# A change to a kernel

A Trainium2 kernel in raw Bass. Each change is traced through the code before it is run; then its result is given, and at the end why.

## The inputs

From the reference program:

~~~python
kernel_name = 'mk_flamingo_gated_d2_seqx_r4_f0cb65'
~~~

The reference program's inputs, by name, type and shape:

~~~text
x: float32 [16, 100, 256]
ctx_1024: float32 [16, 361, 256]
mask_Bx1xSxS2_bk1: bool [16, 1, 100, 361]
g_xattn: float32 [2]
g_ffn: float32 [2]
L0_xattn_Wq: float32 [256, 256]
L0_xattn_bq: float32 [256]
L0_xattn_Wk: float32 [256, 256]
L0_xattn_bk: float32 [256]
L0_xattn_Wv: float32 [256, 256]
L0_xattn_bv: float32 [256]
L0_xattn_Wo: float32 [256, 256]
L0_xattn_bo: float32 [256]
L0_ffn_W_gate_router: float32 [256, 8]
L0_ffn_expert_bias: float32 [8]
L0_ffn_Wg: float32 [8, 256, 192]
L0_ffn_Wu: float32 [8, 256, 192]
L0_ffn_Wd: float32 [8, 192, 256]
L0_ffn_Wg_s: float32 [256, 192]
L0_ffn_Wu_s: float32 [256, 192]
L0_ffn_Wd_s: float32 [192, 256]
L1_xattn_W_q: float32 [256, 256]
L1_xattn_W_k: float32 [256, 256]
L1_xattn_W_v: float32 [256, 256]
L1_xattn_W_o: float32 [256, 256]
L1_xattn_b_o: float32 [256]
L1_ffn_gate_W: float32 [8, 256]
L1_ffn_gate_b: float32 [8]
L1_ffn_wi_W: float32 [1024, 256]
L1_ffn_wi_b: float32 [1024]
L1_ffn_wo_W: float32 [256, 1024]
L1_ffn_wo_b: float32 [256]
L1_ffn_lora_A: float32 [8, 4, 256]
L1_ffn_lora_B: float32 [8, 1024, 4]
~~~

## The kernel

This version passes the check below. Parts that the changes do not touch are left out, as marked.

~~~python
import concourse.bass as bass
from concourse import mybir
from contextlib import ExitStack
F32 = mybir.dt.float32
BF16 = mybir.dt.bfloat16
U8 = mybir.dt.uint8
U32 = mybir.dt.uint32
ALU = mybir.AluOpType
ACT = mybir.ActivationFunctionType
AX = mybir.AxisListType
B, S, S2, D, H = 16, 100, 361, 256, 16
HD = D // H
P = 128
KT = D // P
HH = H // KT
GB = 4
NG = B // GB
GT = GB * S
# ... lines 19 to 22 left out
E, F = 8, 192
FTOT = F + E * F
NFT0 = -(-F // P) + E * F // P
E1, R1, F1 = 8, 4, 1024
NFT1 = F1 // P
EPS = 1e-5
ROUTE_EPS = 1e-20
MASKED = -1e15
SCALE = float(HD) ** -0.5
KPART = [0, 0, 0, 1, 1, 2]
QPART = [0, 1, 2, 0, 1, 0]
NST = len(KPART)
# ... lines 35 to 37 left out
def build(nc, io, out):
    ctx = ExitStack()
    with ctx:
        def sb(name, shape, dt=F32):
            return ctx.enter_context(nc.sbuf_tensor(name, shape, dt))
        def sem(name):
            return ctx.enter_context(nc.semaphore(name))
        def dram(name, shape, dt):
            return nc.dram_tensor(name, shape, dt, kind="Internal").ap()
        ps = ctx.enter_context(nc.psum_tensor("ps", [P, 8, 512], F32))
        x_sb = sb("x_sb", [S, B, D])
        ident = sb("ident", [P, P])
        iota8 = sb("iota8", [S, E])
        w_attn = [{n: sb(f"w{n}{l}", [P, KT, D]) for n in "qkvo"} for l in range(2)]
        bq4 = [sb(f"bq4_{l}", [P, KT]) for l in range(2)]
        bk = [sb(f"bk_{l}", [P, KT]) for l in range(2)]
        bv_b = sb("bv_b", [S, D])
        bo_b = [sb(f"bo_b{l}", [S, D]) for l in range(2)]
        gates = sb("gates", [P, 4])
        stat = sb("stat", [S, B, 6])
        mean_var = sb("mean_var", [S, B, 2])
        var_eps = sb("var_eps", [S, B])
        rstd = sb("rstd", [S, B])
        neg_half = sb("neg_half", [S, B])
        xn = sb("xn", [S, GB, D])
        xT = sb("xT", [P, KT, B * S])
# ... lines 64 to 78 stand in the diff
        sa = [{n: sem(f"a{l}_{n}") for n in AN} for l in range(2)]
        AD = ("ctx", "kst", "mload")
        sd = [{n: [sem(f"a{l}_{n}{p}") for p in range(2)] for n in AD} for l in range(2)]
        for l in range(2):
            sd[l]["kload"] = [[sem(f"a{l}_kload{half}{p}") for p in range(2)] for half in range(2)]
        s0 = {n: sem(f"f0_{n}") for n in ("lgT", "lg_copied", "lg", "sc", "rt", "wT", "wT_copied", "w_stored", "w_bc",
                                          "g", "u", "silu", "gu", "h", "y", "y_copied", "yT", "x")}
        s1 = {n: sem(f"f1_{n}") for n in ("lgT", "lg_copied", "lg", "rt", "rT", "rT_copied", "h_ready", "h", "y",
# ... lines 87 to 108 stand in the diff
        mp = asb("mp", [H, MROWS, S], BF16)
        masku = [asb(f"masku{p}", [S, S2], U8) for p in range(2)]
        maskTu = [asb(f"maskTu{p}", [P, NKT, S], U8) for p in range(2)]
        biasq = [asb(f"biasq{p}", [S, S2], BF16) for p in range(2)]
        biasT = [asb(f"biasT{p}", [P, NKT, S], BF16) for p in range(2)]
        ident_bf = asb("ident_bf", [P, P], BF16)
        oT_sb = asb("oT_sb", [P, HQ * S])
        rec = asb("rec", [S, H])
        on = asb("on", [S, D])
# ... lines 118 to 120 left out
        Wr = asb("Wr", [P, KT, E])
        ebias = asb("ebias", [S, E])
        Wg = asb("Wg", [P, KT, FTOT])
        Wu = asb("Wu", [P, KT, FTOT])
        Wd = asb("Wd", [P, NFT0, D])
# ... lines 126 to 131 left out
        oh = asb("oh", [S, 2, B, E])
        wsel = asb("wsel", [S, B, E])
        wsum = asb("wsum", [S, B])
# ... lines 135 to 143 stand in the diff
        wib = asb("wib", [P, NFT1])
        woT = Wu[:, :, :].rearrange("p k f -> p (k f)")[:, 0:NFT1 * D].rearrange("p (t n) -> p t n", t=NFT1)
        wob = asb("wob", [P, KT])
        BT = asb("BT", [E1 * R1, F1])
# ... lines 148 to 152 left out
        def tile_rows0(i):
            return F - P if i == 1 else P
        def scaled(i):
# ... lines 156 to 172 stand in the diff
                    sp.wait_ge(a["v_ready"], START + 2 * (n - 1))
                    sp.sem_inc(s_held, 1)
                    if l == 0:
                        sp.wait_ge(a["biasT"], START + n - 1)
# ... lines 177 to 190 left out
            def stack_load(l, n, p, idx, half, fresh):
# ... lines 192 to 195 left out
                if not fresh:
                    sp.wait_ge(a["sT"], START + NKT * NHG * (n - 2) + NKT * NHG // 2 * (half + 1))
                    sp.sem_inc(s_held, 1)
                c = slice(half * HH * S2, (half + 1) * HH * S2)
                sp.dma_start(KS[p][0:SROWS, c],
                             scr_k[p].rearrange("j k (d h) n -> (j k d) (h n)", h=H)[:, c]).then_inc(d["kload"][half][p], 16)
# ... lines 202 to 214 stand in the diff
                    stack_load(l, b + 2, u, i + 1, 0, False)
                if has_ctx:
                    ctx_load(l, b + 3, 1 - u, False)
                if has_k:
                    stack_load(l, b + 2, u, i + 1, 1, False)
            def attn(l):
# ... lines 221 to 240 stand in the diff
            sp.wait_ge(s0["w_stored"], START + 16)
            with sp.Fori(0, NG) as g:
                sp.wait_ge(s0["h"], START + scaled(NFT0 - 1) * g)
                sp.sem_inc(s_held, 1)
                sp.dma_start(wbc[:, :, :], scr_w[:, bass.ds(g * GT, GT)].partition_broadcast(P)).then_inc(s0["w_bc"], 16)
            attn(1)
            with sp.Fori(0, NG) as g:
                sp.wait_ge(s1["x"], START + GB * (g + 1))
                sp.sem_inc(s_held, 1)
                sp.dma_start(out[bass.ds(g * GB, GB)].rearrange("b s d -> s b d"),
                             x_sb[:, bass.ds(g * GB, GB), :]).then_inc(s_out, 16)
            sp.wait_ge(s_out, 16 * NG)
        @block.gpsimd
        def _(pool):
# ... lines 255 to 266 stand in the diff
                pool.sem_inc(s_held, 1)
                if not fresh:
                    pool.wait_ge(a["max"], START + H * (n - 1))
                    pool.sem_inc(s_held, 1)
                nc.gpsimd.tensor_scalar(biasq[p][:, :], masku[p][:, :], MASKED, None, ALU.mult).then_inc(a["bias"], 1)
            def biasT_(n, p, fresh):
                a, d = sa[0], sd[0]
                if not fresh:
                    pool.wait_ge(a["sT"], START + 3 * NHG * (n - 1))
                    pool.sem_inc(s_held, 1)
                nc.gpsimd.tensor_scalar(biasT[p][:, :, :], maskTu[p][:, :, :], MASKED, None, ALU.mult).then_inc(a["biasT"], 1)
            def k3(l, n):
                a = sa[l]
# ... lines 280 to 291 stand in the diff
                        k3(l, n)
                        if l == 0:
                            bias(n, u, i + 1, False)
# ... lines 295 to 301 stand in the diff
                    pool.wait_ge(s0["gu"], START + NFT0 * g + i + 1)
                    pool.wait_ge(s0["y"], START + NFT0 * g + i - 1)
                    e = (i - 2) * P // F
# ... lines 305 to 309 left out
                    else:
                        half = F * (e + 1) - (i - 2) * P
                        nc.gpsimd.tensor_tensor(hh[i % 2][0:half, :], gu[i % 2][0:half, :], wbc[0:half, e, :],
                                                ALU.mult).then_inc(s0["h"], 1)
# ... lines 314 to 332 stand in the diff
            act.dma_start(gates[:, 0:2], io["g_xattn"].partition_broadcast(P)).then_inc(s_const, 16)
            act.dma_start(gates[:, 2:4], io["g_ffn"].partition_broadcast(P)).then_inc(s_const, 16)
            act.dma_start(iota8[:, :], io["iota8"].partition_broadcast(S)).then_inc(s_const, 16)
# ... lines 336 to 383 stand in the diff
                    act.wait_ge(d["kst"][stored[0]], 16 * NST * stored[1])
                act.wait_ge(a["k_ready"], START + KT * n + m + 1)
                nc.scalar.activation(kp[:, 0, m, :], ps[:, 4 + m, 0:S2], ACT.Identity, bias=bk[l][:, m:m + 1]).then_inc(a["k1"], 1)
            def k_second(l, n):
                a = sa[l]
                act.wait_ge(a["k_rest1"], START + KT * (n + 1))
                nc.scalar.activation(kp[:, 1, :, :], kr[:, :, :], ACT.Copy).then_inc(a["k2"], 1)
            def v_copy(l, n, p, part):
                a = sa[l]
                act.wait_ge(a["v_ready"], START + 2 * n + part + 1)
                if part == 0:
                    nc.scalar.activation(V1[p][:, 0:2, :, 0:HD],
                                         ps[:, 4, :].rearrange("p (t h e) -> p t h e", t=2, h=H), ACT.Copy).then_inc(a["v_copied"], 1)
                else:
                    nc.scalar.activation(V1[p][0:KROWS[2], 2, :, 0:HD],
                                         ps[0:KROWS[2], 5, 0:D].rearrange("p (h e) -> p h e", h=H), ACT.Copy).then_inc(a["v_copied"], 1)
# ... lines 400 to 420 left out
            def step(l, b, u, i, has_o, has_k, has_b):
# ... lines 422 to 429 left out
                if has_k:
# ... lines 431 to 449 stand in the diff
                step(l, 0, 0, 0, False, True, True)
                step(l, 1, 1, 0, True, True, True)
                with act.Fori(1, B // 2 - 1) as i:
# ... lines 453 to 456 left out
                copy_o(l, B - 1)
# ... lines 458 to 464 stand in the diff
            nc.scalar.activation(wT[:, :].rearrange("e (g n) -> e g n", g=NG), ps[0:E, 0:NG, 0:GT], ACT.Copy).then_inc(s0["wT_copied"], 1)
            with act.Fori(0, NG) as g:
                for i in range(NFT0):
                    rows = tile_rows0(i)
                    act.wait_ge(s0["g"], START + NFT0 * g + i + 1)
                    act.wait_ge(s0["gu"], START + NFT0 * g + max(i - 1, 0))
# ... lines 471 to 482 stand in the diff
                for i in range(NFT1):
                    act.wait_ge(s1["h_ready"], START + NFT1 * g + i + 1)
                    act.wait_ge(s1["y"], START + NFT1 * g + i + 1)
                    nc.scalar.activation(hh[i % 2][:, :], ps[:, i % 2, 0:GT], ACT.Relu, bias=wib[:, i:i + 1]).then_inc(s1["h"], 1)
                act.wait_ge(s1["y"], START + NFT1 * (g + 1) + 2)
                for k in range(KT):
                    nc.scalar.activation(yT[:, k, :], ps[:, 4 + k, 0:GT], ACT.Identity,
# ... lines 490 to 536 stand in the diff
                for t in range(B):
# ... lines 538 to 549 left out
            def route():
                r = s0["rt"]
                sh = [S, B, E]
# ... lines 553 to 583 left out
            def k_rest(l, n, m):
                a = sa[l]
                if m == 0:
                    dve.wait_ge(a["k3"], START + n)
                dve.wait_ge(a["k1"], START + KT * n + m + 1)
                nc.vector.scalar_tensor_tensor(kr[:, m, :], ps[:, 4 + m, 0:S2], bk[l][:, m:m + 1], kp[:, 0, m, :],
                                               ALU.add, ALU.subtract).then_inc(a["k_rest1"], 1)
# ... lines 591 to 629 left out
            def add_attention(l, b):
                a = sa[l]
                dve.wait_ge(a["wo"], START + b + 1)
                nc.vector.tensor_tensor(xb[:, :], ps[0:S, 7, D:2 * D], bo_b[l][:, :], ALU.add).then_inc(a["addb"], 1)
                dve.wait_ge(a["addb"], START + b + 1)
# ... lines 635 to 641 stand in the diff
                    divide(l, b - 1)
                if has_k:
                    k_rest(l, b + 2, 1)
# ... lines 645 to 650 left out
                if has_o:
                    stats(p, b - 1, sa[l]["x"], b)
                if has_b:
                    maxima(l, b + 1, 1 - u, 12, H)
# ... lines 655 to 666 stand in the diff
                    for u in range(2):
                        step(l, 2 * i + u, u, i, True, True, True)
                for b in (B - 2, B - 1):
# ... lines 670 to 687 stand in the diff
                    b = g * GB + t
                    dve.wait_ge(s["yT"], START + KT * g + t // 2 + 1)
                    nc.vector.scalar_tensor_tensor(x_sb[:, b, :], ps[0:S, 6 + t // 2, (t % 2) * D:(t % 2 + 1) * D],
                                                   gates[0:S, 2 + l:3 + l], x_sb[:, b, :],
# ... lines 692 to 698 stand in the diff
                    dve.wait_ge(s0["silu"], START + NFT0 * g + i + 1)
# ... lines 700 to 703 left out
                    else:
                        dve.wait_ge(s0["h"], START + scaled(NFT0 - 1) * g + scaled(max(i - 2, 1)))
                        dst = gu[i % 2]
# ... lines 707 to 752 stand in the diff
                    pe.wait_ge(d["ctx"][p], (48 if l == 0 else 16) * (idx + 1))
                if not isinstance(n, int) or n >= 2:
                    pe.wait_ge(a["v_copied"], START + 2 * (n - 2) + m + 1)
                elif n == 1:
                    pe.wait_ge(a["k_rest1"], START + m + 1)
                for k in range(KT):
                    x = mm(ps[:, 4 + m, 0:S2], w_attn[l]["k"][:, k, m * P:(m + 1) * P], cT[p][:, k, :],
                           start=k == 0, stop=k == KT - 1)
                x.then_inc(a["k_ready"], 1)
            def project_v(l, n, p, part, last_k):
                a = sa[l]
                pe.wait_ge(a["k_rest1"], START + KT * last_k + part + 1)
                for t in ((0, 1), (2,))[part]:
                    dst = ps[0:KROWS[t], 4 + t // 2, (t % 2) * D:(t % 2 + 1) * D]
                    for k in range(KT):
                        x = mm(dst, cT[p][:, k, t * P:t * P + KROWS[t]], w_attn[l]["v"][:, k, :],
                               start=k == 0, stop=k == KT - 1)
                x.then_inc(a["v_ready"], 1)
# ... lines 771 to 827 left out
            def step(l, b, u, i, has_o, has_k, has_b):
# ... lines 829 to 837 left out
                for hg in range(NHG):
# ... lines 839 to 846 left out
                    if hg == 0 and has_o:
                        turn_on(l, b - 1)
                    if hg > 0:
# ... lines 850 to 876 stand in the diff
                    for u in range(2):
# ... lines 878 to 883 left out
            def turn_y(s, g, copies):
                pe.wait_ge(s["y_copied"], START + copies * (g + 1))
                pe.wait_ge(s["x"], START + GB * g)
                for t in range(GB):
                    for k in range(KT):
                        x = nc.tensor.transpose(ps[0:S, 6 + t // 2, (t % 2) * D + k * P:(t % 2) * D + (k + 1) * P],
# ... lines 890 to 902 stand in the diff
            x.then_inc(s0["lg"], 1)
# ... lines 904 to 933 left out
            with pe.Fori(0, NG) as g:
# ... lines 935 to 937 left out
                        down0(i - 2, g)
# ... lines 939 to 949 stand in the diff
                if b % HH == HH - 1:
                    x.then_inc(s1["lg"], 1)
            pe.wait_ge(s1["rt"], START + 6)
# ... lines 953 to 982 left out
def kernel(**inputs):
# ... lines 984 to 1009 left out
    arrays, io = {}, {}
    for n, v in lay.items():
        v = np.ascontiguousarray(v)
        arrays[f"in_{n}"] = v
        io[n] = nc.dram_tensor(f"in_{n}", v.shape, mybir.dt.from_np(v.dtype), kind="ExternalInput").ap()
# ... lines 1015 to 1018 left out
~~~

## The check

Each version is built for the chip and then run in the instruction-level simulator with its race detector on. The run must end, and the outputs must be finite and agree with the reference within bounds. A version can fail by a data race, a semaphore race, a deadlock, NaN or inf, wrong values, a read of memory that it has not written, or a refusal by the build. The simulator fills memory that was never written with NaN and refuses most reads of bytes that still belong to an earlier tile.

## Change 1, to the kernel above

~~~diff
--- before.py
+++ after.py
@@ -64,15 +64,19 @@
         scr_q = dram("scr_q", [B, NST, KT, P, S], BF16)
         scr_k = dram("scr_k", [2, NST, KT, P, S2], BF16)
         scr_w = dram("scr_w", [E, B * S], F32)
+        s_ident = sem("ident_loaded")
+        s_bias = sem("key_query_bias_loaded")
         s_const = sem("const_loaded")
         s_x = [sem(f"x_loaded{g}") for g in range(NG)]
-        s_wa = [sem(f"attn_weights{l}") for l in range(2)]
+        s_wa = [{n: sem(f"attn{l}_w{n}") for n in "kqvo"} for l in range(2)]
+        s_wq = [sem(f"wq_scaled{l}") for l in range(2)]
         s_wf = [sem(f"ffn_weights{l}") for l in range(2)]
         s_setup = sem("setup_vec")
         s_gates = sem("gates_ready")
-        NORMS = ["q0", "f0", "q1", "f1"]
-        sn = {p: {n: sem(f"{p}_{n}") for n in ("stat", "mv", "veps", "rstd", "xn", "xnT", "xT")} for p in NORMS}
-        sq = [{n: sem(f"q{l}_{n}") for n in ("ready", "f32", "split", "stored")} for l in range(2)]
+        Q0, F0, Q1, F1N = range(4)
+        sn = {n: sem(f"norm_{n}") for n in ("stat", "mv", "veps", "rstd", "xn", "xnT", "xT0", "xT1")}
+        sq = [{n: sem(f"q_{n}{u}") for n in ("ready", "q1", "rest1", "q2", "q3", "stored")} for u in range(2)]
+        JQ = NG // 2
         AN = ("k_ready", "k1", "k_rest1", "k2", "k3", "v_ready", "v_copied", "bias", "biasT", "s_ready", "max",
               "mT", "msplit", "sT", "exp", "pv", "o_copied", "oT", "rec", "on", "onv", "onT", "onT_copied", "wo",
               "addb", "x")
@@ -87,22 +91,26 @@
                                           "y_copied", "yT", "x")}
         s_out = sem("out_stored")
         GA = E1 * R1 + E1
+        PARTS_REST = 5 * KT * S2 // 2 + 5 * KT * GT - KT * B * S - 3 * KT * GT
         with ExitStack() as parts:
             def psb(name, shape, dt=F32):
                 return parts.enter_context(nc.sbuf_tensor(name, shape, dt))
             kp = psb("kp", [P, 3, KT, S2], BF16)
             kr = psb("kr", [P, KT, S2])
-            qp = psb("qp", [P, 3, KT, GT], BF16)
+            qr = [psb(f"qr{u}", [P, KT, GT]) for u in range(2)]
+            qp = [psb(f"qp{u}", [P, 3, KT, GT], BF16) for u in range(2)]
         lgT = ctx.enter_context(nc.sbuf_tensor("lgT", [GA, B * S], F32))
         wrT = ctx.enter_context(nc.sbuf_tensor("wrT", [E1 * R1, B * S], F32))
+        gu = [ctx.enter_context(nc.sbuf_tensor(f"gu{p}", [P, GT], F32)) for p in range(2)]
+        hh = [ctx.enter_context(nc.sbuf_tensor(f"hh{p}", [P, GT], F32)) for p in range(2)]
+        yT = ctx.enter_context(nc.sbuf_tensor("yT", [P, KT, GT], F32))
+        parts_rest = ctx.enter_context(nc.sbuf_tensor("parts_rest", [P, PARTS_REST], F32))
         wT, rT = wrT[0:E, :], wrT[:, :]
         def asb(name, shape, dt=F32):
             return ctx.enter_context(nc.sbuf_tensor(name, shape, dt))
         cT = [asb(f"cT{p}", [P, KT, S2]) for p in range(2)]
         KS = [asb(f"KS{p}", [KSROWS, H * S2 + NKT * P - S2], BF16) for p in range(2)]
         QS = [asb(f"QS{p}", [KSROWS, H, S], BF16) for p in range(2)]
-        qf = asb("qf", [P, KT, GT])
-        qr = asb("qr", [P, KT, GT])
         V1 = [asb(f"V1_{p}", [P, NKT, H, HD + 1]) for p in range(2)]
         prob = asb("prob", [P, NKT, NHG, HQ * S])[:, :, :, :]
         mx = asb("mx", [S, H])
@@ -135,9 +143,6 @@
         wrec = asb("wrec", [S, B])
         wtok = asb("wtok", [S, B, E])
         sg = [asb(f"sg{p}", [P, GT]) for p in range(2)]
-        gu = [qr[:, p, :] for p in range(2)]
-        hh = [qf[:, p, :] for p in range(2)]
-        yT = asb("yT", [P, KT, GT])
         WgA = asb("WgA", [P, KT, GA])
         gb_b = asb("gb_b", [S, E1])
         wiT = Wg[:, :, 0:F1]
@@ -156,17 +161,14 @@
             return sum(1 + (t * P // F != (t * P + P - 1) // F) for t in range(i - 1))
         def tile_col0(i):
             return i * P if i < 2 else F + (i - 2) * P
-        NCONST = 16 * 12
+        NCONST = 16 * 9
         NSETUP = 8
         s_held = sem("held_waits")
         START = 1
-        COUNTED = [v for d in (*sn.values(), *sq, *sa, s0, s1) for v in d.values()]
+        COUNTED = [v for d in (sn, *sq, sa[0], s0, sa[1], s1) for v in d.values()]
         block = ctx.enter_context(nc.Block())
         @block.sync
         def _(sp):
-            for g in range(NG):
-                sp.dma_start(x_sb[:, g * GB:(g + 1) * GB, :],
-                             io["x"][g * GB:(g + 1) * GB].rearrange("b s d -> s b d")).then_inc(s_x[g], 16)
             def ctx_load(l, n, p, fresh):
                 a, d = sa[l], sd[l]
                 if not fresh:
@@ -202,13 +204,34 @@
                 c = slice(half * HH * S, (half + 1) * HH * S)
                 sp.dma_start(QS[p][0:SROWS].rearrange("r h n -> r (h n)")[:, c],
                              scr_q[n].rearrange("j k (d h) n -> (j k d) (h n)", h=H)[:, c]).then_inc(d["kload"][half][p], 16)
-            def q_store(l, g):
-                sp.wait_ge(sq[l]["split"], START + 4 * (g + 1))
+            def q_store(l, g, u, j):
+                q = sq[u]
+                sp.wait_ge(q["q3"], START + l * JQ + j + 1)
                 sp.sem_inc(s_held, 1)
-                for j in range(NST):
+                for r in range(NST):
                     for k in range(KT):
-                        sp.dma_start(scr_q[bass.ds(g * GB, GB), j, k].rearrange("b p n -> p b n"),
-                                     qp[:, QPART[j], k, :].rearrange("p (b n) -> p b n", b=GB)).then_inc(sq[l]["stored"], 16)
+                        sp.dma_start(scr_q[bass.ds(g * GB, GB), r, k].rearrange("b p n -> p b n"),
+                                     qp[u][:, QPART[r], k, :].rearrange("p (b n) -> p b n", b=GB)).then_inc(q["stored"], 16)
+            def x_load():
+                for g in range(NG):
+                    sp.dma_start(x_sb[:, g * GB:(g + 1) * GB, :],
+                                 io["x"][g * GB:(g + 1) * GB].rearrange("b s d -> s b d")).then_inc(s_x[g], 16)
+            def later_weights():
+                sp.dma_start(Wr[:, :, :], io["L0_ffn_W_gate_router"].rearrange("(k p) e -> p k e", p=P)).then_inc(s_wf[0], 16)
+                for w, sh, ro in ((Wg, "L0_ffn_Wg_s", "L0_ffn_Wg"), (Wu, "L0_ffn_Wu_s", "L0_ffn_Wu")):
+                    sp.dma_start(w[:, :, 0:F], io[sh].rearrange("(k p) f -> p k f", p=P)).then_inc(s_wf[0], 16)
+                    for k in range(KT):
+                        sp.dma_start(w[:, k, F:FTOT].rearrange("p (e f) -> p e f", e=E),
+                                     io[ro][:, k * P:(k + 1) * P].rearrange("e p f -> p e f")).then_inc(s_wf[0], 16)
+                sp.dma_start(Wd[:, 0, :], io["L0_ffn_Wd_s"][0:P]).then_inc(s_wf[0], 16)
+                sp.dma_start(Wd[0:F - P, 1, :], io["L0_ffn_Wd_s"][P:F]).then_inc(s_wf[0], 16)
+                sp.dma_start(Wd[:, 2:, :], io["L0_ffn_Wd"].rearrange("e f d -> (e f) d").rearrange("(t p) d -> p t d", p=P)).then_inc(s_wf[0], 16)
+                for n in "kqvo":
+                    sp.dma_start(w_attn[1][n][:, :, :], io[f"L1_xattn_W_{n}"].rearrange("(k p) n -> p k n", p=P)).then_inc(s_wa[1][n], 16)
+                sp.dma_start(WgA[:, :, 0:E1 * R1], io["loraAT"].rearrange("(k p) n -> p k n", p=P)).then_inc(s_wf[1], 16)
+                sp.dma_start(WgA[:, :, E1 * R1:GA], io["gateT"].rearrange("(k p) n -> p k n", p=P)).then_inc(s_wf[1], 16)
+                sp.dma_start(wib[:, :], io["L1_ffn_wi_b"]).then_inc(s_wf[1], 16)
+                sp.dma_start(BT[:, :], io["loraBT"]).then_inc(s_wf[1], 16)
             def step(l, b, u, i, has_ctx, has_k):
                 if has_k:
                     k_store(l, b + 2, u, i + 1)
@@ -221,20 +244,32 @@
                 if l == 1:
                     sp.wait_ge(sa[0]["x"], START + B)
                 ctx_load(l, 0, 0, True)
+                if l == 0:
+                    x_load()
                 ctx_load(l, 1, 1, True)
-                with sp.Fori(0, NG) as g:
-                    q_store(l, g)
-                sp.wait_ge(sq[l]["stored"], START + 16 * NST * KT * NG)
+                if l == 0:
+                    sp.wait_ge(s_setup, NSETUP)
                 for n in range(2):
                     k_store(l, n, n, 0)
+                q_store(l, 0, 0, 0)
+                sp.wait_ge(sq[0]["stored"], START + 16 * NST * KT * (l * JQ + 1))
+                for n in range(2):
                     for half in range(2):
                         stack_load(l, n, n, 0, half, True)
+                q_store(l, 1, 1, 0)
+                with sp.Fori(1, NG // 2) as j:
+                    for u in range(2):
+                        q_store(l, 2 * j + u, u, j)
+                for u in range(2):
+                    sp.wait_ge(sq[u]["stored"], START + 16 * NST * KT * JQ * (l + 1))
                 ctx_load(l, 2, 0, False)
                 with sp.Fori(0, B // 2 - 2) as i:
                     for u in range(2):
                         step(l, 2 * i + u, u, i, True, True)
                 for b in range(B - 4, B - 2):
                     step(l, b, b % 2, b // 2, b + 3 < B, True)
+                if l == 0:
+                    later_weights()
             attn(0)
             sp.wait_ge(s0["wT_copied"], START + 1)
             sp.dma_start(scr_w, wT[:, :]).then_inc(s0["w_stored"], 16)
@@ -255,12 +290,15 @@
             nc.gpsimd.memset(neg_half[:, :], -0.5).then_inc(s_setup, 1)
             for c in COUNTED:
                 pool.sem_inc(c, START)
+            for p in range(2):
+                nc.gpsimd.memset(KS[p][:, :], 1.0).then_inc(s_setup, 1)
+                nc.gpsimd.memset(V1[p][:, :, :, :], 1.0).then_inc(s_setup, 1)
+            pool.wait_ge(s_setup, NSETUP)
             def norm(p):
-                pool.wait_ge(sn[p]["mv"], START + B)
-                nc.gpsimd.tensor_scalar(var_eps[:, :], mean_var[:, :, 1], EPS, None, ALU.add).then_inc(sn[p]["veps"], 1)
-                pool.wait_ge(sn[p]["veps"], START + 1)
-                pool.wait_ge(s_setup, NSETUP)
-                nc.gpsimd.tensor_tensor(rstd[:, :], var_eps[:, :], neg_half[:, :], ALU.pow).then_inc(sn[p]["rstd"], 1)
+                pool.wait_ge(sn["mv"], START + B * (p + 1))
+                nc.gpsimd.tensor_scalar(var_eps[:, :], mean_var[:, :, 1], EPS, None, ALU.add).then_inc(sn["veps"], 1)
+                pool.wait_ge(sn["veps"], START + p + 1)
+                nc.gpsimd.tensor_tensor(rstd[:, :], var_eps[:, :], neg_half[:, :], ALU.pow).then_inc(sn["rstd"], 1)
             def bias(n, p, idx, fresh):
                 a, d = sa[0], sd[0]
                 pool.wait_ge(d["ctx"][p], 48 * (idx + 1))
@@ -280,12 +318,20 @@
                 pool.wait_ge(a["k2"], START + n + 1)
                 nc.gpsimd.tensor_tensor(kp[:, 2, :, :], kr[:, :, :], kp[:, 1, :, :], ALU.subtract).then_inc(a["k3"], 1)
             def attn(l):
-                norm(NORMS[2 * l])
-                for n in range(2):
-                    if l == 0:
-                        bias(n, n, 0, True)
-                        biasT_(n, n, True)
-                    k3(l, n)
+                k3(l, 0)
+                norm(2 * l)
+                k3(l, 1)
+                if l == 0:
+                    bias(0, 0, 0, True)
+                with pool.Fori(0, NG // 2) as j:
+                    for u in range(2):
+                        q = sq[u]
+                        pool.wait_ge(q["q2"], START + l * JQ + j + 1)
+                        nc.gpsimd.tensor_tensor(qp[u][:, 2, :, :], qr[u][:, :, :], qp[u][:, 1, :, :], ALU.subtract).then_inc(q["q3"], 1)
+                if l == 0:
+                    biasT_(0, 0, True)
+                    bias(1, 1, 0, True)
+                    biasT_(1, 1, True)
                 with pool.Fori(0, B // 2 - 1) as i:
                     for u in range(2):
                         n = 2 * i + u + 2
@@ -295,7 +341,7 @@
                             biasT_(n, u, False)
             attn(0)
             pool.wait_ge(sa[0]["x"], START + B)
-            norm("f0")
+            norm(F0)
             with pool.Fori(0, NG) as g:
                 pool.wait_ge(s0["w_bc"], START + 16 * (g + 1))
                 for i in range(2, NFT0):
@@ -314,19 +360,19 @@
                         pool.wait_ge(s0["h"], START + own + 1)
                         nc.gpsimd.tensor_tensor(hh[i % 2][half:P, :], gu[i % 2][half:P, :], wbc[half:P, e + 1, :],
                                                 ALU.mult).then_inc(s0["h"], 1)
-            pool.wait_ge(s0["x"], START + B)
             attn(1)
             pool.wait_ge(sa[1]["x"], START + B)
-            norm("f1")
+            norm(F1N)
         @block.scalar
         def _(act):
-            act.dma_start(ident[:, :], io["ident"]).then_inc(s_const, 16)
-            act.dma_start(w_attn[0]["k"][:, :, :], io["L0_xattn_Wk"].rearrange("(k p) n -> p k n", p=P)).then_inc(s_wa[0], 16)
-            act.dma_start(w_attn[0]["q"][:, :, :], io["L0_xattn_Wq"].rearrange("(k p) n -> p k n", p=P)).then_inc(s_wa[0], 16)
-            act.dma_start(bq4[0][:, :], io["L0_xattn_bq"]).then_inc(s_const, 16)
-            act.dma_start(bk[0][:, :], io["L0_xattn_bk"]).then_inc(s_const, 16)
-            act.dma_start(w_attn[0]["v"][:, :, :], io["L0_xattn_Wv"].rearrange("(k p) n -> p k n", p=P)).then_inc(s_wa[0], 16)
-            act.dma_start(w_attn[0]["o"][:, :, :], io["L0_xattn_Wo"].rearrange("(k p) n -> p k n", p=P)).then_inc(s_wa[0], 16)
+            w0 = [w_attn[0][n] for n in "kqvo"]
+            act.dma_start(w0[0][:, :, :], io["L0_xattn_Wk"].rearrange("(k p) n -> p k n", p=P)).then_inc(s_wa[0]["k"], 16)
+            act.dma_start(bk[0][:, :], io["L0_xattn_bk"]).then_inc(s_bias, 16)
+            act.dma_start(bq4[0][:, :], io["L0_xattn_bq"]).then_inc(s_bias, 16)
+            act.dma_start(ident[:, :], io["ident"]).then_inc(s_ident, 16)
+            act.dma_start(w0[1][:, :, :], io["L0_xattn_Wq"].rearrange("(k p) n -> p k n", p=P)).then_inc(s_wa[0]["q"], 16)
+            act.dma_start(w0[2][:, :, :], io["L0_xattn_Wv"].rearrange("(k p) n -> p k n", p=P)).then_inc(s_wa[0]["v"], 16)
+            act.dma_start(w0[3][:, :, :], io["L0_xattn_Wo"].rearrange("(k p) n -> p k n", p=P)).then_inc(s_wa[0]["o"], 16)
             act.dma_start(bv_b[:, :], io["L0_xattn_bv"].partition_broadcast(S)).then_inc(s_const, 16)
             act.dma_start(bo_b[0][:, :], io["L0_xattn_bo"].partition_broadcast(S)).then_inc(s_const, 16)
             act.dma_start(bo_b[1][:, :], io["L1_xattn_b_o"].partition_broadcast(S)).then_inc(s_const, 16)
@@ -336,48 +382,35 @@
             act.dma_start(ebias[:, :], io["L0_ffn_expert_bias"].partition_broadcast(S)).then_inc(s_const, 16)
             act.dma_start(gb_b[:, :], io["L1_ffn_gate_b"].partition_broadcast(S)).then_inc(s_const, 16)
             act.dma_start(wob[:, :], io["L1_ffn_wo_b"]).then_inc(s_const, 16)
-            act.dma_start(Wr[:, :, :], io["L0_ffn_W_gate_router"].rearrange("(k p) e -> p k e", p=P)).then_inc(s_wf[0], 16)
-            for w, sh, ro in ((Wg, "L0_ffn_Wg_s", "L0_ffn_Wg"), (Wu, "L0_ffn_Wu_s", "L0_ffn_Wu")):
-                act.dma_start(w[:, :, 0:F], io[sh].rearrange("(k p) f -> p k f", p=P)).then_inc(s_wf[0], 16)
-                for k in range(KT):
-                    act.dma_start(w[:, k, F:FTOT].rearrange("p (e f) -> p e f", e=E),
-                                  io[ro][:, k * P:(k + 1) * P].rearrange("e p f -> p e f")).then_inc(s_wf[0], 16)
-            act.dma_start(Wd[:, 0, :], io["L0_ffn_Wd_s"][0:P]).then_inc(s_wf[0], 16)
-            act.dma_start(Wd[0:F - P, 1, :], io["L0_ffn_Wd_s"][P:F]).then_inc(s_wf[0], 16)
-            act.dma_start(Wd[:, 2:, :], io["L0_ffn_Wd"].rearrange("e f d -> (e f) d").rearrange("(t p) d -> p t d", p=P)).then_inc(s_wf[0], 16)
-            for n, key in (("k", "W_k"), ("q", "W_q"), ("v", "W_v"), ("o", "W_o")):
-                act.dma_start(w_attn[1][n][:, :, :], io[f"L1_xattn_{key}"].rearrange("(k p) n -> p k n", p=P)).then_inc(s_wa[1], 16)
-            act.dma_start(WgA[:, :, 0:E1 * R1], io["loraAT"].rearrange("(k p) n -> p k n", p=P)).then_inc(s_wf[1], 16)
-            act.dma_start(WgA[:, :, E1 * R1:GA], io["gateT"].rearrange("(k p) n -> p k n", p=P)).then_inc(s_wf[1], 16)
-            act.dma_start(wib[:, :], io["L1_ffn_wi_b"]).then_inc(s_wf[1], 16)
-            act.dma_start(BT[:, :], io["loraBT"]).then_inc(s_wf[1], 16)
-            act.wait_ge(s_const, NCONST)
-            nc.scalar.activation(gates[:, :], gates[:, :], ACT.Tanh).then_inc(s_gates, 1)
-            nc.scalar.activation(bq4[0][:, :], bq4[0][:, :], ACT.Copy, scale=SCALE).then_inc(s_gates, 1)
-            nc.scalar.activation(ident_bf[:, :], ident[:, :], ACT.Copy).then_inc(s_gates, 1)
-            act.wait_ge(s_setup, NSETUP)
-            act.wait_ge(s_gates, 3)
-            def norm(p, more):
+            act.wait_ge(s_bias, 32)
+            def norm(p):
                 with act.Fori(0, NG // 2) as j:
                     for u in range(2):
                         g = 2 * j + u
-                        act.wait_ge(sn[p]["xnT"], START + GB * (g + 1))
+                        act.wait_ge(sn["xnT"], START + GB + B * p + GB * (g + 1))
                         nc.scalar.activation(xT[:, :, bass.ds(g * GT, GT)], ps[:, 2 * u:2 * u + KT, 0:GT],
-                                             ACT.Copy).then_inc(sn[p]["xT"], 1)
-                        more(g, u)
-            def copy_q(l):
-                def run(g, u):
-                    act.wait_ge(sq[l]["split"], START + 4 * g)
-                    for k in range(KT):
-                        act.wait_ge(sq[l]["ready"], START + KT * g + k + 1)
-                        nc.scalar.activation(qf[:, k, :], ps[:, 4 + k, 0:GT], ACT.Identity, scale=SCALE,
-                                             bias=bq4[l][:, k:k + 1]).then_inc(sq[l]["f32"], 1)
-                return run
+                                             ACT.Copy).then_inc(sn[f"xT{u}"], 1)
+            def scale_q(l):
+                act.wait_ge(s_wa[l]["q"], 16)
+                nc.scalar.activation(w_attn[l]["q"][:, :, :], w_attn[l]["q"][:, :, :], ACT.Copy, scale=SCALE).then_inc(s_wq[l], 1)
+                if l == 0:
+                    nc.scalar.activation(bq4[0][:, :], bq4[0][:, :], ACT.Copy, scale=SCALE).then_inc(s_wq[l], 1)
+                    act.wait_ge(s_wq[l], 2)
+            def split_q(l):
+                with act.Fori(0, NG // 2) as j:
+                    for u in range(2):
+                        q = sq[u]
+                        act.wait_ge(q["stored"], START + 16 * NST * KT * (l * JQ + j))
+                        for m in range(KT):
+                            act.wait_ge(q["ready"], START + KT * (l * JQ + j) + m + 1)
+                            nc.scalar.activation(qp[u][:, 0, m, :], ps[:, 2 * u + m, 0:GT], ACT.Identity,
+                                                 bias=bq4[l][:, m:m + 1]).then_inc(q["q1"], 1)
+                        act.wait_ge(q["rest1"], START + KT * (l * JQ + j + 1))
+                        nc.scalar.activation(qp[u][:, 1, :, :], qr[u][:, :, :], ACT.Copy).then_inc(q["q2"], 1)
             def copy_logits(s, n):
-                def run(g, u):
+                for g in range(NG):
                     act.wait_ge(s["lgT"], START + g + 1)
-                    nc.scalar.activation(lgT[0:n, bass.ds(g * GT, GT)], ps[0:n, 4 + u, 0:GT], ACT.Copy).then_inc(s["lg_copied"], 1)
-                return run
+                    nc.scalar.activation(lgT[0:n, g * GT:(g + 1) * GT], ps[0:n, 4 + g, 0:GT], ACT.Copy).then_inc(s["lg_copied"], 1)
             def k_first(l, n, m, stored):
                 a, d = sa[l], sd[l]
                 if m == 0 and stored is not None:
@@ -431,19 +464,30 @@
                     k_second(l, b + 2)
                 exps(l, b, 1)
                 if has_b:
-                    v_copy(l, b + 1, 1 - u, 0)
+                    for part in range(2):
+                        v_copy(l, b + 1, 1 - u, part)
                 exps(l, b, 2)
-                if has_b:
-                    v_copy(l, b + 1, 1 - u, 1)
                 exps(l, b, 3)
                 if has_b:
                     max_load(l, b + 1, 1 - u)
             def attn(l):
-                norm(NORMS[2 * l], copy_q(l))
-                for n in range(2):
-                    for m in range(KT):
-                        k_first(l, n, m, (0, 1) if n else None)
-                    k_second(l, n)
+                if l == 1:
+                    act.wait_ge(s0["w_stored"], START + 16)
+                for m in range(KT):
+                    k_first(l, 0, m, None)
+                scale_q(l)
+                k_second(l, 0)
+                norm(2 * l)
+                for m in range(KT):
+                    k_first(l, 1, m, (0, 1))
+                k_second(l, 1)
+                split_q(l)
+                if l == 0:
+                    act.wait_ge(s_ident, 16)
+                    nc.scalar.activation(ident_bf[:, :], ident[:, :], ACT.Copy).then_inc(s_gates, 1)
+                    act.wait_ge(s_const, NCONST)
+                    nc.scalar.activation(gates[:, :], gates[:, :], ACT.Tanh).then_inc(s_gates, 1)
+                    act.wait_ge(s_setup, NSETUP)
                 for part in range(2):
                     v_copy(l, 0, 0, part)
                 max_load(l, 0, 0)
@@ -458,7 +502,8 @@
                 copy_on(l, B - 1)
             attn(0)
             act.wait_ge(sa[0]["x"], START + B)
-            norm("f0", copy_logits(s0, E))
+            norm(F0)
+            copy_logits(s0, E)
             act.wait_ge(s0["lg"], START + 1)
             nc.scalar.activation(sc[:, :, :], ps[0:S, 6, 0:B * E], ACT.Sigmoid).then_inc(s0["sc"], 1)
             act.wait_ge(s0["wT"], START + 1)
@@ -471,12 +516,12 @@
                     nc.scalar.activation(sg[i % 2][0:rows, :], ps[0:rows, i % 2, 0:GT], ACT.Silu).then_inc(s0["silu"], 1)
                 act.wait_ge(s0["y"], START + NFT0 * (g + 1))
                 nc.scalar.activation(yT[:, :, :], ps[:, 4:4 + KT, 0:GT], ACT.Copy).then_inc(s0["y_copied"], 1)
-            act.wait_ge(s0["x"], START + B)
             act.dma_start(wiT[:, :, :], io["wiT"].rearrange("(k p) n -> p k n", p=P)).then_inc(s_wf[1], 16)
             act.dma_start(woT[:, :, :], io["woT"].rearrange("(t p) n -> p t n", p=P)).then_inc(s_wf[1], 16)
             attn(1)
             act.wait_ge(sa[1]["x"], START + B)
-            norm("f1", copy_logits(s1, GA))
+            norm(F1N)
+            copy_logits(s1, GA)
             act.wait_ge(s1["rT"], START + 1)
             nc.scalar.activation(rT[:, :].rearrange("e (g n) -> e g n", g=NG), ps[0:E1 * R1, 0:NG, 0:GT], ACT.Copy).then_inc(s1["rT_copied"], 1)
             with act.Fori(0, NG) as g:
@@ -490,47 +535,34 @@
                                          bias=wob[:, k:k + 1]).then_inc(s1["y_copied"], 1)
         @block.vector
         def _(dve):
-            for p in range(2):
-                nc.vector.memset(KS[p][:, :], 1.0).then_inc(s_setup, 1)
-                nc.vector.memset(V1[p][:, :, :, :], 1.0).then_inc(s_setup, 1)
             nc.vector.memset(bq4[1][:, :], 0.0).then_inc(s_setup, 1)
             nc.vector.memset(bk[1][:, :], 0.0).then_inc(s_setup, 1)
             nc.vector.memset(ps[:, 6, :], 0.0).then_inc(s_setup, 1)
             def stats(p, b, done, count):
-                n = sn[p]
                 dve.wait_ge(done, START + count)
                 dve.sem_inc(s_held, 1)
-                nc.vector.bn_stats(stat[:, b, :], x_sb[:, b, :]).then_inc(n["stat"], 1)
+                nc.vector.bn_stats(stat[:, b, :], x_sb[:, b, :]).then_inc(sn["stat"], 1)
             def stats_end(p):
-                n = sn[p]
-                dve.wait_ge(n["stat"], START + B)
+                dve.wait_ge(sn["stat"], START + B * (p + 1))
                 for b in range(B):
-                    nc.vector.bn_aggr(mean_var[:, b, :], stat[:, b, :]).then_inc(n["mv"], 1)
-            def norm(p, more):
-                n = sn[p]
-                dve.wait_ge(n["rstd"], START + 1)
+                    nc.vector.bn_aggr(mean_var[:, b, :], stat[:, b, :]).then_inc(sn["mv"], 1)
+            def norm(p):
+                dve.wait_ge(sn["rstd"], START + p + 1)
+                with dve.Fori(0, NG) as g:
+                    for t in range(GB):
+                        b = g * GB + t
+                        dve.wait_ge(sn["xnT"], START + B * p + b + 1)
+                        nc.vector.tensor_scalar(xn[:, t, :], x_sb[:, b, :], mean_var[:, bass.ds(b, 1), 0], rstd[:, bass.ds(b, 1)],
+                                                ALU.subtract, ALU.mult).then_inc(sn["xn"], 1)
+            def split_q(l):
                 with dve.Fori(0, NG // 2) as j:
                     for u in range(2):
-                        g = 2 * j + u
-                        dve.wait_ge(n["xnT"], START + GB * g)
-                        for t in range(GB):
-                            b = g * GB + t
-                            nc.vector.tensor_scalar(xn[:, t, :], x_sb[:, b, :], mean_var[:, bass.ds(b, 1), 0], rstd[:, bass.ds(b, 1)],
-                                                    ALU.subtract, ALU.mult).then_inc(n["xn"], 1)
-                        more(g, u)
-            def split_q(l):
-                def run(g, u):
-                    q = sq[l]
-                    dve.wait_ge(q["f32"], START + KT * (g + 1))
-                    dve.wait_ge(q["stored"], START + 16 * NST * KT * g)
-                    nc.vector.tensor_copy(qp[:, 0, :, :], qf[:, :, :]).then_inc(q["split"], 1)
-                    dve.wait_ge(q["split"], START + 4 * g + 1)
-                    nc.vector.tensor_tensor(qr[:, :, :], qf[:, :, :], qp[:, 0, :, :], ALU.subtract).then_inc(q["split"], 1)
-                    dve.wait_ge(q["split"], START + 4 * g + 2)
-                    nc.vector.tensor_copy(qp[:, 1, :, :], qr[:, :, :]).then_inc(q["split"], 1)
-                    dve.wait_ge(q["split"], START + 4 * g + 3)
-                    nc.vector.tensor_tensor(qp[:, 2, :, :], qr[:, :, :], qp[:, 1, :, :], ALU.subtract).then_inc(q["split"], 1)
-                return run
+                        q = sq[u]
+                        dve.wait_ge(q["q3"], START + l * JQ + j)
+                        for m in range(KT):
+                            dve.wait_ge(q["q1"], START + KT * (l * JQ + j) + m + 1)
+                            nc.vector.scalar_tensor_tensor(qr[u][:, m, :], ps[:, 2 * u + m, 0:GT], bq4[l][:, m:m + 1], qp[u][:, 0, m, :],
+                                                           ALU.add, ALU.subtract).then_inc(q["rest1"], 1)
             def pick(r, n):
                 sh = [S, B, E]
                 dve.wait_ge(r, START + 1)
@@ -635,7 +667,7 @@
                 nc.vector.scalar_tensor_tensor(x_sb[:, b, :], xb[:, :], gates[0:S, l:l + 1], x_sb[:, b, :],
                                                ALU.mult, ALU.add).then_inc(a["x"], 1)
             def step(l, b, u, i, has_o, has_k, has_b):
-                p = NORMS[2 * l + 1]
+                p = 2 * l + 1
                 if has_k:
                     k_rest(l, b + 2, 0)
                 if has_o:
@@ -655,12 +687,17 @@
                 if has_b:
                     split_max(l, b + 1, (u, i + 1))
             def attn(l):
-                norm(NORMS[2 * l], split_q(l))
-                for n in range(2):
-                    for m in range(KT):
-                        k_rest(l, n, m)
+                for m in range(KT):
+                    k_rest(l, 0, m)
+                norm(2 * l)
+                for m in range(KT):
+                    k_rest(l, 1, m)
+                split_q(l)
                 maxima(l, 0, 0, 0, H)
                 split_max(l, 0, None)
+                if l == 0:
+                    dve.wait_ge(s_const, NCONST)
+                    dve.wait_ge(s_gates, 2)
                 step(l, 0, 0, 0, False, True, True)
                 step(l, 1, 1, 0, True, True, True)
                 with dve.Fori(1, B // 2 - 1) as i:
@@ -670,18 +707,16 @@
                     step(l, b, b % 2, b // 2, True, False, b + 1 < B)
                 divide(l, B - 1)
                 add_attention(l, B - 1)
-                stats(NORMS[2 * l + 1], B - 1, sa[l]["x"], B)
-                stats_end(NORMS[2 * l + 1])
-            dve.wait_ge(s_const, NCONST)
+                stats(2 * l + 1, B - 1, sa[l]["x"], B)
+                stats_end(2 * l + 1)
             for g in range(NG):
                 dve.wait_ge(s_x[g], 16)
                 for t in range(GB):
-                    x = nc.vector.bn_stats(stat[:, g * GB + t, :], x_sb[:, g * GB + t, :]).then_inc(sn["q0"]["stat"], 1)
-            stats_end("q0")
-            dve.wait_ge(s_gates, 3)
+                    x = nc.vector.bn_stats(stat[:, g * GB + t, :], x_sb[:, g * GB + t, :]).then_inc(sn["stat"], 1)
+            stats_end(Q0)
             attn(0)
             dve.wait_ge(sa[0]["x"], START + B)
-            norm("f0", lambda g, u: None)
+            norm(F0)
             route()
             def residual(s, l, g):
                 for t in range(GB):
@@ -692,7 +727,7 @@
                                                    ALU.mult, ALU.add).then_inc(s["x"], 1)
                 if l == 0:
                     for t in range(GB):
-                        stats("q1", g * GB + t, s["x"], g * GB + t + 1)
+                        stats(Q1, g * GB + t, s["x"], g * GB + t + 1)
             with dve.Fori(0, NG) as g:
                 for i in range(NFT0):
                     rows = tile_rows0(i)
@@ -707,46 +742,47 @@
                     nc.vector.tensor_tensor(dst[0:rows, :], ps[0:rows, 2 + i % 2, 0:GT], sg[i % 2][0:rows, :],
                                             ALU.mult).then_inc(s0["gu"], 1)
                 residual(s0, 0, g)
-            stats_end("q1")
+            stats_end(Q1)
             dve.wait_ge(s0["x"], START + B)
             attn(1)
             dve.wait_ge(sa[1]["x"], START + B)
-            norm("f1", lambda g, u: None)
+            norm(F1N)
             choose()
             with dve.Fori(0, NG) as g:
                 residual(s1, 1, g)
         @block.tensor
         def _(pe):
             mm = nc.tensor.matmul
-            def norm(p, more):
-                n = sn[p]
+            def norm(p):
+                if p == Q0:
+                    pe.sem_inc(sn["xnT"], GB)
                 with pe.Fori(0, NG // 2) as j:
                     for u in range(2):
                         g = 2 * j + u
-                        pe.wait_ge(n["xT"], START + g)
+                        pe.wait_ge(sn[f"xT{u}"], START + JQ * p + j)
                         for t in range(GB):
-                            pe.wait_ge(n["xn"], START + GB * g + t + 1)
+                            pe.wait_ge(sn["xn"], START + B * p + GB * g + t + 1)
                             for k in range(KT):
                                 x = nc.tensor.transpose(ps[:, 2 * u + k, t * S:(t + 1) * S], xn[:, t, k * P:(k + 1) * P], ident[0:S, 0:S])
-                            x.then_inc(n["xnT"], 1)
-                        pe.wait_ge(n["xT"], START + g + 1)
-                        more(g, u)
+                            x.then_inc(sn["xnT"], 1)
+            def normed(p):
+                for u in range(2):
+                    pe.wait_ge(sn[f"xT{u}"], START + JQ * (p + 1))
             def project_q(l):
-                def run(g, u):
-                    pe.wait_ge(sq[l]["f32"], START + KT * g)
-                    for m in range(KT):
-                        for k in range(KT):
-                            x = mm(ps[:, 4 + m, 0:GT], w_attn[l]["q"][:, k, m * P:(m + 1) * P], xT[:, k, bass.ds(g * GT, GT)],
-                                   start=k == 0, stop=k == KT - 1)
-                        x.then_inc(sq[l]["ready"], 1)
-                return run
+                with pe.Fori(0, NG // 2) as j:
+                    for u in range(2):
+                        q = sq[u]
+                        pe.wait_ge(q["rest1"], START + KT * (l * JQ + j))
+                        for m in range(KT):
+                            for k in range(KT):
+                                x = mm(ps[:, 2 * u + m, 0:GT], w_attn[l]["q"][:, k, m * P:(m + 1) * P],
+                                       xT[:, k, bass.ds((2 * j + u) * GT, GT)], start=k == 0, stop=k == KT - 1)
+                            x.then_inc(q["ready"], 1)
             def logits(s, w, n):
-                def run(g, u):
-                    pe.wait_ge(s["lg_copied"], START + g)
+                for g in range(NG):
                     for k in range(KT):
-                        x = mm(ps[0:n, 4 + u, 0:GT], w[:, k, :], xT[:, k, bass.ds(g * GT, GT)], start=k == 0, stop=k == KT - 1)
+                        x = mm(ps[0:n, 4 + g, 0:GT], w[:, k, :], xT[:, k, g * GT:(g + 1) * GT], start=k == 0, stop=k == KT - 1)
                     x.then_inc(s["lgT"], 1)
-                return run
             def project_k(l, n, p, idx, m):
                 a, d = sa[l], sd[l]
                 if m == 0:
@@ -850,27 +886,38 @@
                         weigh(l, b, u, hg - 1)
                     if hg == 1 and has_o:
                         project_o(l, b - 1)
-                    if hg in (1, 2) and has_b:
-                        project_v(l, b + 1, 1 - u, hg - 1, b + 2 if has_k else B - 1)
+                    if hg == 1 and has_b:
+                        for part in range(2):
+                            project_v(l, b + 1, 1 - u, part, b + 2 if has_k else B - 1)
                 weigh(l, b, u, NHG - 1)
                 if has_b:
                     turn_max(l, b + 1, b)
             def attn(l):
-                pe.wait_ge(s_wa[l], 16 * 4)
-                norm(NORMS[2 * l], project_q(l))
-                pe.wait_ge(sq[l]["f32"], START + KT * NG)
+                pe.wait_ge(s_wa[l]["k"], 16)
+                for m in range(KT):
+                    project_k(l, 0, 0, 0, m)
+                norm(2 * l)
+                for m in range(KT):
+                    project_k(l, 1, 1, 0, m)
+                pe.wait_ge(s_wq[l], 1)
+                normed(2 * l)
+                project_q(l)
+                pe.wait_ge(s_wa[l]["v"], 16)
+                pe.wait_ge(s_wa[l]["o"], 16)
+                for part in range(2):
+                    project_v(l, 0, 0, part, 1)
+                for u in range(2):
+                    pe.wait_ge(sq[u]["rest1"], START + KT * JQ * (l + 1))
                 pe.sem_inc(sa[l]["exp"], 2)
                 pe.sem_inc(sa[l]["pv"], NHG)
-                for n in range(2):
-                    for m in range(KT):
-                        project_k(l, n, n, 0, m)
-                for part in range(2):
-                    project_v(l, 0, 0, part, 1)
                 for half in range(2):
                     pe.wait_ge(sd[l]["kload"][half][0], 32)
                 for h in range(H):
                     score(l, 0, 0, h)
                 turn_max(l, 0, None)
+                if l == 0:
+                    pe.wait_ge(s_setup, NSETUP)
+                    pe.wait_ge(s_gates, 1)
                 step(l, 0, 0, 0, False, True, True)
                 step(l, 1, 1, 0, True, True, True)
                 with pe.Fori(1, B // 2 - 1) as i:
@@ -890,13 +937,13 @@
                                                 yT[:, k, t * S:(t + 1) * S], ident[:, :])
                     if t % 2:
                         x.then_inc(s["yT"], 1)
-            pe.wait_ge(s_const, NCONST)
-            pe.wait_ge(s_setup, NSETUP)
-            pe.wait_ge(s_gates, 3)
+            pe.wait_ge(s_ident, 16)
             attn(0)
             pe.wait_ge(sa[0]["x"], START + B)
             pe.wait_ge(s_wf[0], 16 * 10)
-            norm("f0", logits(s0, Wr, E))
+            norm(F0)
+            normed(F0)
+            logits(s0, Wr, E)
             pe.wait_ge(s0["lg_copied"], START + NG)
             for b in range(B):
                 x = nc.tensor.transpose(ps[0:S, 6, b * E:(b + 1) * E], lgT[0:E, b * S:(b + 1) * S], ident[0:E, 0:E])
@@ -939,11 +986,12 @@
                 down0(NFT0 - 2, g)
                 down0(NFT0 - 1, g)
                 turn_y(s0, g, 1)
-            pe.wait_ge(s0["x"], START + B)
             attn(1)
             pe.wait_ge(sa[1]["x"], START + B)
             pe.wait_ge(s_wf[1], 16 * 6)
-            norm("f1", logits(s1, WgA, GA))
+            norm(F1N)
+            normed(F1N)
+            logits(s1, WgA, GA)
             pe.wait_ge(s1["lg_copied"], START + NG)
             for b in range(B):
                 x = nc.tensor.transpose(ps[0:S, 6 + b // HH, (b % HH) * GA:(b % HH + 1) * GA], lgT[:, b * S:(b + 1) * S], ident[0:GA, 0:GA])
~~~

### Trace

1. Hunks in order.
- Semaphores: adds `s_ident`, `s_bias`, per-letter `s_wa`, `s_wq`. One `sn` set serves all four norms; `sq` is per parity u.
- Parts region: `qr`, `qp` are doubled. `gu`, `hh`, `yT`, `parts_rest` now lie over them.
- `NCONST` becomes 144.
- Sync: x load, q stores, K stores and late weights are reordered.
- Pool: takes over the `KS`/`V1` memsets and `q3`, and starts attention with `k3`.
- Scalar: K first, then `scale_q`, `norm`, `split_q`. Logits are static, in banks 4 to 7. Both V copies follow `exps(l, b, 1)`.
- Vector: one norm counter, new `split_q`, later const waits.
- Tensor: `project_k` for n=0 comes before `norm`; Q uses banks 2u+m; both V parts are at hg 1. The early `s_const`, `s_setup`, `s_gates` waits are replaced by `s_ident`.

2. Do the two layouts of the parts region end together?
- Old names: kp 4332, kr 2888, qr 2×3200, qp 2×4800, total 23220 B.
- New names: lgT 6400, wrT 6400, gu 3200, hh 3200, yT 3200, total 22400 B. `PARTS_REST` = 1805+4000-3200-2400 = 205 words = 820 B, which gives 23220.
- The byte sums agree. Allocation rounding is not printed.

3. Aliased lifetimes.
- Layer 1 `kr` covers the start of `wrT`. Scalar waits `s0["w_stored"]` at 17 before `k_first`, and `kr` follows `k1`.
- `kp` over `lgT` follows `k_ready`, which Tensor raises after its lgT transposes.
- `qp` over gu/hh/yT follows `ready`, behind the norm, which needs every `x` and so every read of yT. Layer 0 q stores are waited in full by Sync before `ctx_load(l, 2, 0, False)`.
- All are ordered.

4. Counts.
- `s_const`: 12 loads minus ident, bq, bk = 9. `s_bias` = 32.
- Setup: Pool 1+4, Vector 3 = 8.
- `s_wf[0]`: 1+3+3+3 = 10. `s_wf[1]`: 4 on Sync and 2 on Scalar = 6.
- Layer 1 key `L1_xattn_W_{n}` matches the old names.

5. `xn` slots.
- Tensor adds 4 to `xnT`. Vector's wait for global token G is START+G+1. The transpose of token G-4 brings the count to START+4+(G-4)+1, the same.
- G=0 waits for 2 (1+4 present), G=17 for START+18, G=63 for START+64.
- `xT0`/`xT1` rise by 2 per norm, and the waits are START+2p+j. Closed by `pe.wait_ge(sn[f"xT{u}"], START + JQ * p + j)`.

6. Q split.
- Scalar overwrites `qp[u]` after `stored` START+192(2l+j). Vector overwrites `qr[u]` after `q3` START+2l+j. Pool's third part follows `q2`.
- Banks 2u+m are rewritten after `rest1` START+2(2l+j). For j=0 `normed` guards the norm's evacuation.
- Scaling moved into Wq and bq, once per layer; the wait on `s_wq` at 1 can be met only by the first of Scalar's in-order increments. bq4[1] is zero.
- The arithmetic is unchanged.

7. Can the reordered start deadlock?
- Sync's `k_store(0)` needs `k3(0)`, which Pool issues before `norm(0)`. `k_first(1)` needs that store. `k3(1)` precedes the Q loop, and `q_store(0)` needs q3 of j=0.
- No cycle appears.

8. Moved reads.
- bk[0] in `k_rest` follows `k1`, after `act.wait_ge(s_bias, 32)`. KS loads follow Sync's setup wait, and V1 copies follow Scalar's.
- `ident_bf` is waited after `score` and `turn_max` of b=0. Their bodies are left out, so whether they read it is not shown. `maxima` takes the parity p, which fits Vector reading `biasq` itself.

9. Both V parts at hg 1.
- Part 1 waits for `k_rest1` of b+2, m=1. Scalar's `k_second` before `exps(l, b, 1)` needs the same value, so that projection is issued no later than the weigh at hg 2. Its exact place is left out.
- The V1 overwrite follows `v_ready`, behind the earlier weigh on the in-order Tensor queue.

10. Removed `s0["x"]` waits.
- The wiT/woT loads follow `s0["y"]` START+NFT0·NG, after all gate/up matmuls. Banks 4 and 5 were evacuated before the last `turn_y`. Banks 0 to 3, 6 and 7 are written only after the norm or later.
- Logits use four banks, one each, and bank 6 transposes follow `lg_copied`.

11. Who orders the START increments before the first counted waits?
- Pool does `pool.sem_inc(c, START)` on each semaphore in `COUNTED`, with `k_ready` and `k1` far down the list.
- In the old code Tensor's `norm` waited `xT` at START and then for `xn`, behind Pool's `rstd`, before any `k_ready` increment.
- Now Tensor waits only `s_ident`, `s_wa[0]["k"]` and `d["ctx"][0]`, all DMA semaphores. `project_k` with n=0 takes neither branch (`n >= 2`, `elif n == 1`).
- So it may issue `k_ready` +1 for m=0 and +1 for m=1 with no relation to Pool.

12. Following that to Scalar.
- It has waited only `s_bias`, then `act.wait_ge(a["k_ready"], START + KT * n + m + 1)`, which is 2 for m=0.
- The value 2 can come from Pool's 1 plus Tensor's m=0, or from Tensor's m=0 plus m=1 while Pool's is still to come. Two different sets of increments meet one wait.
- Nothing between m=0 and m=1 holds Tensor: n=0 has no `k_rest1` wait.
- The data is right either way, since bank 4 is complete in both cases, but this is the ambiguity that the check names.

13. Is `k1` alike? Scalar's m=1 wait is 3, which needs all three increments and so orders Pool's `k_ready` START. That does not order Pool's later increment of `k1`. Vector's m=0 wait for `k1` is 2, met by START plus m=0 or by m=0 plus m=1. Vector's earlier `stat` wait is a full count of 17, which proves only the start of Pool's list. The same ambiguity stands.

14. Weighing. Buffers, banks and values close as far as printed. The remaining risks are hidden `ident_bf` reads and allocation rounding. The firm finding is the loss of order between Pool's START increments and Tensor's first `k_ready` increments. It is met at the first K projection, ahead of everything else. The forecast is a semaphore race, with doubt only about how strictly the detector judges a wait whose data is safe in either case.

Verdict before the run: it fails with a semaphore race (chance of passing: 40 in 100).

### Result

The version failed with a semaphore race.

~~~text
SemaphoreRace: Activation (I-1067) waits for semaphore $141 a0_k_ready >= 2, which can be met by Pool (I-695) (incremented it to 1), PE (I-4240) (incremented it to 2) and also by PE (I-4240) (incremented it to 2), PE (I-4242) (incremented it to 3): on hardware the wait may pass after either.
~~~

## Trying a fix

Steps 11 to 13 found it. I-695 is Pool's START; I-4240 and I-4242 are Tensor's m=0 and m=1. Tensor needs Pool's START on `k_ready` first; waiting for Pool's whole list gives it. Its last semaphore, `s1["x"]`, supplies that, also covering `k1` and the `xnT` addition of 4.

~~~diff
--- before.py
+++ after.py
@@ -939,4 +939,5 @@
                         x.then_inc(s["yT"], 1)
             pe.wait_ge(s_ident, 16)
+            pe.wait_ge(s1["x"], START)
             attn(0)
             pe.wait_ge(sa[0]["x"], START + B)
~~~

Only Pool can bring `s1["x"]` to 1 this early, and its other START increments precede that one. `k_ready`, then `k1` and `k_rest1`, now follow the list, while Vector's early `stat` and `mv` waits need full counts. Pool reaches the increments without waiting on Tensor, so no cycle is added. Rounding of the aliased region and faults in left-out readers remain the risks. Chance of passing: 75 in 100.

The patched version failed with a data race.

~~~text
RaceCondition: Single-core race (core 0)
WRITE(qp1) without proper synchronization with prior op READ(cT0) which is PE instruction #57, but this WRITE is only synchronized with PE instructions through #48.
Prior Instruction I-4362 :  PE Matmult wait:S[a0_k_rest1]>=4 out=[dt.float32@ps_set+2048:[[4096, 128], [1, 256]]] in=[dt.float32@wv0_set:[[512, 128], [1, 256]], dt.float32@cT0_set:[[722, 128], [1, 128]]] start_tensor_calc=True stop_tensor_calc=False tile_size=(128, 128) tile_position=(0, 0) 
Current Instruction I-803 :  PL TensorTensor wait:S[q_q21]>=R[Pool_tmp_798] out=[dt.bfloat16@qp1_set+1600:[[2400, 128], [1, 800]]] in=[dt.float32@qr1_set:[[800, 128], [1, 800]], dt.bfloat16@qp1_set+800:[[2400, 128], [1, 800]]] op=AluOpType.subtract  update:S[q_q31]++1
~~~

### A second try, on top of the first

The run passed the semaphore race; an aliasing fault that it hid now shows. Pool's I-803, waiting for `q_q21`, writes the third part of `qp1` (offset 1600, 800 elements), while Tensor's earlier I-4362, waiting for `k_rest1` at 4, reads `cT0`. They should be separate buffers. Step 2 compared unrounded bytes. If every tensor rounds to 32 B, likely from the overlap, `kp` 4332 takes 4352 and `kr` 2888 takes 2912; with 6400 and 9600 the old layout ends at 23264. The new one takes 22400, then 820 rounded to 832, ending at 23232. `cT0` then starts under the last 32 B of `qp1`. The change's `PARTS_REST` line sets this. A wait would leave live bytes shared. Eight more words make 852 B, rounded to 864, and end at 23264.

~~~diff
--- before.py
+++ after.py
@@ -92,5 +92,5 @@
         s_out = sem("out_stored")
         GA = E1 * R1 + E1
-        PARTS_REST = 5 * KT * S2 // 2 + 5 * KT * GT - KT * B * S - 3 * KT * GT
+        PARTS_REST = 5 * KT * S2 // 2 + 5 * KT * GT - KT * B * S - 3 * KT * GT + 8
         with ExitStack() as parts:
             def psb(name, shape, dt=F32):
~~~

With rounding to 32 B both layouts end at 23264, so `qp1` no longer reaches `cT0`. Rounding to 64 B would also close, both ending at 23296; 16 B would give no overlap and contradicts the message. The cost is 32 B or 64 B per partition, and the free space is not printed. The other risk is a further ordering fault behind this one, above all a left-out reader of `ident_bf` or of the aliased buffers. Chance of passing: 80 in 100.

The patched version passed the check.

The run confirms that both faults are gone; the patched version was not run on a chip. The first patch only settles an ambiguity that the check reports and that, by the code, a chip would not be harmed by; the second removes an overlap that a chip would meet. Given up are Tensor's start before Pool's list ends, and 32 or 64 B of space. No run tested the eight words alone. `k1` and `xnT` needed no cover: `k3` and `rstd` already put Vector's waits behind Pool's STARTs. In the first forecast, `mv` is not Vector's wait: `pool.wait_ge(sn["mv"]`. In the second try, "A wait would leave live bytes shared" is too strong. By the printed lines Pool could wait for both `v_ready` increments of n=0 before its first third part: `project_q` needs no third part, and Sync reloads `cT0` only after all Q stores. That wait was not run. The rounding unit is inferred.

## Why change 1 failed

For a wait for at least a count, an increment left out of the count is safe if it is ordered after the wait or after the increments that were counted. The message states the ambiguity. Before the change Tensor's `norm` came first and stood behind Pool's `rstd`, so behind the whole list.

By the code a chip would not be harmed by this wait: a missing START only makes it pass later, and either way m=0 has completed. Not run on a chip.

The second fault has its own rule: where a later layout reuses a region and the next buffer follows it, it must end no earlier than the first layout after each tensor's allocation is rounded. A filler equal to the raw sum leaves out the padding between tensors. Otherwise the next buffer starts inside the longer layout, which is a fault where both are live. Here both are: the context in `cT0` is already loaded when Pool writes the Q parts, and nothing orders the read of it by `project_v` before that write.

The trace in hindsight. The forecast was right, by the right cause. Steps 11 and 12 decided it. Step 2 left the allocation rounding open, and the second run closed it against the change: equal raw sums did not make equal ends. "All are ordered" in step 3 is false for the same reason, since the end of `qp1` also shared bytes with `cT0`, which the step does not list.

Step 10 is false in "Banks 0 to 3, 6 and 7 are written only after the norm or later": the norm itself writes banks 2u+k, that is 0 to 3. Nothing follows from it. Step 13 is false in its twin on `k1`: `k_rest` for m=0 first waits `dve.wait_ge(a["k3"], START + n)`, which for n=0 needs Pool's START on `k3`. Pool issues that after its START on `k1`, since `AN` lists `k1` first.

Step 6 is false in saying that scaling moved into bq: the old code already scaled `bq4[0]` by `SCALE`, and only the scaling of Wq is new. Steps 7, 8 and 9 lean on the left-out bodies of `k_store`, `score`, `turn_max` and `step`. The first result settles that the detector objects even where the data is safe. The patched version passed, so the early `ident_bf` reads feared in step 8 did not show as a fault.

To carry over. When work is moved ahead of a phase that used to wait on another engine, check that the starting offset of each counted semaphore is still ordered before any increments by others that could meet a wait without it. When two layouts share a region, compare their ends after rounding each tensor, not by raw byte sums.
